# A change to a kernel

A Trainium2 kernel in raw Bass. Each change is traced through the code before it is run; then its result is given, and at the end why.

## The inputs

From the reference program:

~~~python
kernel_name = 'mk_seq_postln_d1_jaxref_r8_d99791'
_drawn_inputs = setup_inputs
def setup_inputs(seed: int=0):
    np.random.seed(seed)
    _w = jnp.asarray
    def _L0_attn_setup():
        import jax, jax.numpy as jnp
        import numpy as np
        D_MODEL = 128
        N_HEADS = 16
        HEAD_DIM = D_MODEL // N_HEADS
        SCALE = HEAD_DIM ** (-0.5)
        MIN_VAL = jnp.finfo(jnp.float32).min
        def _split_heads(y):
            B, T, _ = y.shape
            return y.reshape(B, T, N_HEADS, HEAD_DIM).transpose(0, 2, 1, 3)
        key = jax.random.key(seed)
        ks = jax.random.split(key, 7)
        B, T = (1, 256)
        s = D_MODEL ** (-0.5)
        return {'x': jax.random.normal(ks[0], (B, T, D_MODEL), dtype=jnp.float32), 'Wq': jax.random.normal(ks[1], (D_MODEL, D_MODEL), dtype=jnp.float32) * s, 'Wk1': jax.random.normal(ks[2], (D_MODEL, D_MODEL), dtype=jnp.float32) * s, 'Wk2': jax.random.normal(ks[3], (D_MODEL, D_MODEL), dtype=jnp.float32) * s, 'Wv': jax.random.normal(ks[4], (D_MODEL, D_MODEL), dtype=jnp.float32) * s, 'Wo': jax.random.normal(ks[5], (D_MODEL, D_MODEL), dtype=jnp.float32) * s, 'lambda_logit': jnp.zeros((N_HEADS,), dtype=jnp.float32)}
    _L0_attn_in = _L0_attn_setup()
    def _L0_ffn_setup():
        import jax, jax.numpy as jnp
        import numpy as np
        E = 8
        K = 2
        D = 128
        H = 4 * D
        EPS = 1e-05
        TEMP = 1.5
        key = jax.random.key(seed)
        ks = jax.random.split(key, 6)
        B, T = (2, 256)
        x = jax.random.normal(ks[0], (B, T, D), dtype=jnp.float32)
        gamma = jnp.ones((D,), dtype=jnp.float32)
        beta = jnp.zeros((D,), dtype=jnp.float32)
        router_w = jax.random.normal(ks[1], (E, D), dtype=jnp.float32) * 0.02
        W1 = jax.random.normal(ks[2], (E, D, H), dtype=jnp.float32) * 0.02
        W2 = jax.random.normal(ks[3], (E, H, D), dtype=jnp.float32) * 0.02
        return {'x': x, 'gamma': gamma, 'beta': beta, 'router_w': router_w, 'W1': W1, 'W2': W2}
    _L0_ffn_in = _L0_ffn_setup()
    _d = {'L0_attn_x': _L0_attn_in['x'], 'L0_attn_Wq': _L0_attn_in['Wq'], 'L0_attn_Wk1': _L0_attn_in['Wk1'], 'L0_attn_Wk2': _L0_attn_in['Wk2'], 'L0_attn_Wv': _L0_attn_in['Wv'], 'L0_attn_Wo': _L0_attn_in['Wo'], 'L0_attn_lambda_logit': _L0_attn_in['lambda_logit'], 'L0_ffn_gamma': _L0_ffn_in['gamma'], 'L0_ffn_beta': _L0_ffn_in['beta'], 'L0_ffn_router_w': _L0_ffn_in['router_w'], 'L0_ffn_W1': _L0_ffn_in['W1'], 'L0_ffn_W2': _L0_ffn_in['W2']}
    _x0 = _d['L0_attn_x']
    _d['L0_attn_x'] = jax.random.normal(jax.random.fold_in(jax.random.key(seed), 1), (8, 512, 128), dtype=_x0.dtype)
    del _x0
    return _d
def setup_inputs(seed=0):
    import zlib
    import numpy as np
    out = dict(_drawn_inputs(seed))
    spreads = {'L0_attn_lambda_logit': (0.0, 0.8), 'L0_ffn_gamma': (1.0, 0.6), 'L0_ffn_beta': (0.0, 0.8)}
    factors = {'L0_ffn_router_w': 8.0, 'L0_ffn_W1': 8.0, 'L0_ffn_W2': 8.0}
    for name, (base, spread) in spreads.items():
        noise = np.random.default_rng([zlib.crc32(name.encode()), seed]).standard_normal(out[name].shape)
        drawn = base * np.exp(spread * noise) if base else spread * noise
        out[name] = jnp.asarray(drawn.astype(out[name].dtype))
    for name, factor in factors.items():
        out[name] = (out[name] * factor).astype(out[name].dtype)
    return out
~~~

## The kernel

This version passes the check below. Parts that the changes do not touch are left out, as marked.

~~~python
import concourse.bass as bass
from concourse import mybir
from contextlib import ExitStack
FP32, BF16 = mybir.dt.float32, mybir.dt.bfloat16
INT32, UINT32 = mybir.dt.int32, mybir.dt.uint32
ALU, ACT, AX = mybir.AluOpType, mybir.ActivationFunctionType, mybir.AxisListType
B, T, D = 8, 512, 128
NH, HD = 16, 8
P = 128
NT = T // P
E, F = 8, 512
NF = F // P
TOP = 2
TILES = (TOP * T + E * (P - 1)) // P
CHUNKS = [range(c, min(c + NT, TILES)) for c in range(0, TILES, NT)]
QUAD = 4
NG = NH // QUAD
UNITS = NH * NT
WIDE = 512
STRIP = P // QUAD
# ... lines 21 to 27 left out
LAG_COPY = LAG_TRANS + 1
LAG_ABS = 5
# ... lines 30 to 76 stand in the diff
for _c in range(SLOTS):
# ... lines 78 to 91 stand in the diff
    for name, slot in POST_SLOTS.items():
        put(slot, "post", name)
    for name, slots in (("weights", WEIGHT_SLOTS), ("turn", TURN_SLOTS), ("hidden", HIDDEN_SLOTS),
                        ("expert", EXPERT_SLOTS), ("y_out", Y_OUT_SLOTS), ("scatter", SCATTER_SLOTS),
                        ("gather", GATHER_SLOTS), ("combine", COMBINE_SLOTS)):
        for i, slot in enumerate(slots):
            put(slot, "post", name, i)
    for n, slot in enumerate(PREP_SLOTS):
# ... lines 100 to 112 left out
STACK = 3 * len(WINDOWS) * HD
class Signal:
    def __init__(self, sem, per_batch, step=1, credit=CREDIT):
        self.sem, self.per, self.step, self.credit = sem, per_batch, step, credit
    def after(self, batch, n):
        return max((batch * self.per + n) * self.step + self.credit, 1)
def build(nc, x, wqT, wk1T, wk2T, wvT, woT, lam, gamma, beta, rwT, w12, out):
    ctx = ExitStack()
    with ctx:
        def sb(name, shape, dt=FP32):
            return ctx.enter_context(nc.sbuf_tensor(name, shape, dt))
        def pb(name, shape):
            return ctx.enter_context(nc.psum_tensor(name, shape, FP32))
        signals = []
        def signal(name, per_batch, step=1):
            signals.append(Signal(ctx.enter_context(nc.semaphore(name)), per_batch, step))
            return signals[-1]
        def pool_dma(name, per_batch):
            return Signal(ctx.enter_context(nc.semaphore(name)), per_batch, 16, 0)
# ... lines 132 to 142 stand in the diff
        rw_sb = sb("rw_sb", [P, E])
        before = sb("before", [P, P])
        ones = sb("ones", [P, P])
        place_sb = sb("place_sb", [E, NT, P])
        start_sb = sb("start_sb", [E, NT + 1, E])
        turn_no = sb("turn_no", [1, TILES, E])
        x_in = sb("x_in", [P, NT, D])
# ... lines 150 to 157 stand in the diff
        stack = sb("stack", [STACK, 3, NH, T], BF16)
        neg_max = sb("neg_max", [P, 2, 2, 2])
        sums = sb("sums", [P, 2, UNITS])
        inv_l2 = sb("inv_l2", [P, UNITS])
# ... lines 162 to 165 left out
        diffT = sb("diffT", [P, DIFF_RING, WIDE])
        abs_sum = sb("abs_sum", [P, UNITS])
        guard = sb("guard", [P, UNITS])
        inv_den = sb("inv_den", [P, UNITS])
        denT = sb("denT", [P, T])
# ... lines 171 to 177 stand in the diff
        mv = sb("mv", [P, 2, NT, 2])
        var_eps = sb("var_eps", [P, 3, NT])
        rstd = sb("rstd", [P, 3, NT])
        route_in = sb("route_in", [P, NT, E])
# ... lines 182 to 186 left out
        first = sb("first", [P, 2, NT])
# ... lines 188 to 203 left out
        x1_twice = sb("x1_twice", [P, 2, NT, D])
        acc = sb("acc", [P, NT, D])
        y_out = sb("y_out", [P, NT, D])
        scores = pb("scores", [P, 2, 2, 512])
# ... lines 208 to 214 stand in the diff
        lam_spread = ctx.enter_context(nc.semaphore("lam_spread"))
        lam_exp = ctx.enter_context(nc.semaphore("lam_exp"))
        lam_done = ctx.enter_context(nc.semaphore("lam_done"))
# ... lines 218 to 224 left out
        parts_out = signal("parts_out", sum(PARTS_STORED), 16)
# ... lines 226 to 244 stand in the diff
        expert_psum = signal("expert_psum", len(CHUNKS) + 2 * TILES)
# ... lines 246 to 257 left out
        attnT_done = signal("attnT_done", 1)
# ... lines 259 to 269 left out
        router_exp = signal("router_exp", 1)
# ... lines 271 to 292 left out
        wide = side + [scores[:, i, k, :] for i in range(2) for k in range(2)]
# ... lines 294 to 327 left out
        def chunks(b, stages, slot, lag):
            c = slot - lag
            if c >= 0:
                return [(b, c)] if "attention" in stages else []
            if "trail" in stages or ("attention" in stages and b):
                return [(b - 1, c + SLOTS)]
            return []
        def ring_e(n, c):
            return (n * SLOTS + c) % EXP_RING
# ... lines 337 to 346 stand in the diff
        def task_bank(n, task):
            return wide[bank_of[n, task]] if (n, task) in bank_of else None
        def side_tasks(b, slot, lag=0):
            if slot < lag:
                b, slot = b - 1, slot + SLOTS
            for task, n in side_list(b, slot - lag):
                yield task, n, task_bank(n, task)
        def tiles(ap):
            return ap.rearrange("p (t d) -> p t d", t=NT)
        block = ctx.enter_context(nc.Block())
        @block.sync
        def _(sp):
# ... lines 359 to 411 left out
            def body(b, stages):
                for slot in range(SLOTS):
                    if slot == 0 and b + 1 < B:
                        sp.wait_ge(prep_psum.sem, prep_psum.after(b, 1))
                        sp.dma_start(x_in[:, :, :], rows(x, b + 1)).then_inc(x_loaded.sem, 16)
                    if slot == 0 and 0 <= b - 1 < B:
                        sp.wait_ge(r1_done.sem, r1_done.after(b - 2, 1))
                        sp.dma_start(x_res[:, :, :], rows(x, b - 1)).then_inc(res_loaded.sem, 16)
# ... lines 420 to 425 stand in the diff
                    if b + 1 < B and slot >= STACK_SLOT and slot - STACK_SLOT < NG - 1:
                        stack_part(b + 1, slot - STACK_SLOT)
                    if b + 1 < B and slot == SLOTS - 1:
                        stack_part(b + 1, NG - 1)
            sp.wait_ge(consts_made, CONSTS)
            for i in range(2):
                sp.dma_start(pools(x_sorted[i]), xg[:, :, :]).then_inc(sorted_cleared, 16)
# ... lines 433 to 438 left out
        def _(pool):
            nc.gpsimd.memset(ident[:, :], 0.0).then_inc(consts_made, 1)
            nc.gpsimd.memset(causal_bf[:, :], 0.0).then_inc(consts_made, 1)
            nc.gpsimd.memset(ones_row[:, :], 1.0).then_inc(consts_made, 1)
            nc.gpsimd.memset(minus_half[:, :, :], -0.5).then_inc(consts_made, 1)
# ... lines 444 to 449 stand in the diff
            for k in range(NT):
                nc.gpsimd.memset(place_sb[:, k, :], float(k * P)).then_inc(consts_made, 1)
            nc.gpsimd.memset(start_sb[:, 0:NT, :], float(P)).then_inc(consts_made, 1)
            nc.gpsimd.memset(start_sb[:, NT, :], 1.0).then_inc(consts_made, 1)
            pool.wait_ge(consts_made, CONSTS - 6)
# ... lines 455 to 460 left out
            nc.gpsimd.affine_select(out=start_sb[:, 0:NT, :], in_=start_sb[:, 0:NT, :], compare_op=ALU.is_gt, fill=0.0,
                                    base=0, pattern=[[0, NT], [1, E]], channel_multiplier=-1).then_inc(consts_made, 1)
            nc.gpsimd.affine_select(out=start_sb[:, NT, :], in_=start_sb[:, NT, :], compare_op=ALU.is_ge, fill=0.0,
                                    base=0, pattern=[[1, E]], channel_multiplier=-1).then_inc(consts_made, 1)
            pool.wait_ge(consts_made, CONSTS - 1)
            nc.gpsimd.tensor_copy(ident_bf[:, :], ident[:, :]).then_inc(consts_made, 1)
# ... lines 467 to 491 stand in the diff
                        pool.wait_ge(scaled_done.sem, scaled_done.after(n, SCALED[c + 1]))
                        nc.gpsimd.tensor_tensor(diff[:, ring, :], diff[:, ring, :], exps[:, ring, 0, :], ALU.subtract)\
                            .then_inc(diff_done.sem, 1)
                    for task, n, bank in side_tasks(b, slot, 2 * LAG_SIDE):
# ... lines 496 to 529 left out
                        if name == "norm3":
                            pool.wait_ge(last_moments.sem, last_moments.after(n, 1))
                            nc.gpsimd.tensor_scalar(var_eps[:, 2, :], mv[:, 1, :, 1], EPS, None, ALU.add)\
                                .then_inc(last_eps.sem, 1)
# ... lines 534 to 540 stand in the diff
            act.wait_ge(lam_spread, 1)
            nc.scalar.activation(lam_all[:, :], side[0][:, 0:NH], ACT.Exp, scale=-1.0).then_inc(lam_exp, 1)
            def body(b, stages):
                for slot in range(SLOTS):
                    for k in range(2):
                        for n, c in chunks(b, stages, slot, LAG_EXP):
                            ring = ring_e(n, c)
# ... lines 548 to 550 left out
                            else:
# ... lines 552 to 559 stand in the diff
                        for n, c in chunks(b, stages, slot, LAG_COPY) if k == 0 else ():
                            m, used = earlier(n, c, DIFF_RING)
                            act.wait_ge(trans_done.sem, trans_done.after(n, c + 1))
                            act.wait_ge(pv_done.sem, pv_done.after(m, pv_done_for(used)))
                            nc.scalar.activation(diffT[:, ring_d(n, c), :], trans[:, :], ACT.Copy)\
                                .then_inc(diffT_copied.sem, 1)
                    for task, n, bank in side_tasks(b, slot):
# ... lines 567 to 571 left out
                        if name == "proj":
                            z = task[2]
                            act.wait_ge(psum_of(task).sem, psum_of(task).after(n, psum_count[task]))
                            act.wait_ge(parts_out.sem, parts_out.after(n - 1, sum(PARTS_STORED)))
                            nc.scalar.activation(parts[:, z, 0, :], bank[:, :], ACT.Copy,
                                                 scale=SCALE if z == 0 else 1.0).then_inc(hi_made.sem, 1)
# ... lines 578 to 584 stand in the diff
                            nc.scalar.activation(denT[:, :], bank[:, :], ACT.Copy).then_inc(denT_copied.sem, 1)
                        if name == "xn_T":
                            act.wait_ge(psum_of(task).sem, psum_of(task).after(n, psum_count[task]))
                            act.wait_ge(post_psum.sem, post_psum.after(n - 1, psum_count[("post", "logits")]))
# ... lines 589 to 619 left out
        def _(dve):
            dve.wait_ge(lam_exp, 1)
            nc.vector.tensor_scalar_add(lam_all[:, :], lam_all[:, :], 1.0).then_inc(lam_done, 1)
# ... lines 623 to 629 stand in the diff
                for t in range(NT):
                    nc.vector.bn_stats(stats[:, i, t, :], src[:, t, :])
                nc.vector.drain()
                for t in range(NT):
                    last = nc.vector.bn_aggr(mv[:, i, t, :], stats[:, i, t, :])
                return last
            def normalise(dst, src, i, scale):
                for t in range(NT):
                    last = nc.vector.tensor_scalar(dst[:, t, :], src[:, t, :], mv[:, i, t, 0:1],
# ... lines 639 to 678 left out
            def body(b, stages):
                for slot in range(SLOTS):
# ... lines 681 to 689 left out
                    for task, n, bank in side_tasks(b, slot, LAG_SIDE):
# ... lines 691 to 700 left out
                            nc.vector.tensor_copy(parts[:, z, 1, :], rest[:, :]).then_inc(mid_made.sem, 1)
# ... lines 702 to 716 stand in the diff
                        if name == "out_proj":
# ... lines 718 to 729 left out
                        if name == "logits":
                            dve.wait_ge(psum_of(task).sem, psum_of(task).after(n, psum_count[task]))
                            logits = bank[:, 0:NT * E].rearrange("p (t e) -> p t e", t=NT)
# ... lines 733 to 791 left out
                        if name == "finish":
                            dve.wait_ge(y_stored.sem, y_stored.after(n - 1, 1))
# ... lines 794 to 815 stand in the diff
                                                           scalar=coef[:, i:i + 1], in1=exps[:, ring, 0, :],
                                                           op0=ALU.mult, op1=ALU.subtract).then_inc(diff_dve_done.sem, 1)
                    route(b, stages, slot, 1)
                    for n, c in chunks(b, stages, slot, 0):
                        m, used = earlier(n, c, 2)
# ... lines 821 to 828 stand in the diff
                                    AX.X, ALU.max, negate=True).then_inc(max_done.sem, 1)
                    route(b, stages, slot, 2)
# ... lines 831 to 840 stand in the diff
                        if (c + 1) % (SLOTS // 2) == 0:
                            i = (c + 1) // (SLOTS // 2)
                            half = slice((i - 1) * UNITS // 2, i * UNITS // 2)
                            dve.wait_ge(den_done.sem, den_done.after(n, 2 * i - 1))
# ... lines 845 to 851 stand in the diff
                                v_next[:, :, :].rearrange("p t (h d) -> p t h d", d=HD)[:, :, g:NH:NG, :])
                        last.then_inc(v_copied.sem, 1)
            run(dve, body)
        @block.tensor
        def _(pe):
            pe.wait_ge(weights_in, 9 * 16)
# ... lines 858 to 864 stand in the diff
                    freed, m, k = bank_waits[n, task]
                    pe.wait_ge(freed.sem, freed.after(m, k))
                if name == "x_T":
                    pe.wait_ge(x_loaded.sem, x_loaded.after(n, 1))
                    for t in range(NT):
                        last = nc.tensor.transpose(bank[:, t * P:(t + 1) * P], x_in[:, t, :], ident[:, :])
                if name == "proj":
                    pe.wait_ge(xT_copied.sem, xT_copied.after(n, 1))
                    last = nc.tensor.matmul(bank[:, :], wq_sb[:, task[2], :], xT[:, :], start=True, stop=True)
                if name == "values":
                    pe.wait_ge(xT_copied.sem, xT_copied.after(n, 1))
                    for t in range(NT):
                        last = nc.tensor.matmul(bank[:, t * P:(t + 1) * P], xT[:, t * P:(t + 1) * P], wv_sb[:, :],
# ... lines 878 to 886 stand in the diff
                        last = nc.tensor.matmul(bank[:, t * P:(t + 1) * P], attnT[:, t * P:(t + 1) * P], wo_sb[:, :],
                                                start=True, stop=True)
                if name == "xn_T":
                    pe.wait_ge(xh_done.sem, xh_done.after(n, 1))
                    for t in range(NT):
                        last = nc.tensor.transpose(bank[:, t * P:(t + 1) * P], xh[:, t, :], ident[:, :])
                if name == "logits":
                    pe.wait_ge(xnT_copied.sem, xnT_copied.after(n, 1))
                    for t in range(NT):
                        last = nc.tensor.matmul(bank[:, t * E:(t + 1) * E], xnT[:, t * P:(t + 1) * P], rw_sb[:, :],
                                                start=True, stop=True)
                if name == "count":
                    pe.wait_ge(route_step.sem, route_step.after(n, ROUTE_STEPS - 1))
                    for t in range(NT):
                        last = nc.tensor.matmul(bank[0:E, 0:1], hit[:, 2, t, :], ones[:, 0:1],
# ... lines 902 to 927 left out
                if name == "expert":
                    j = task[2]
                    pe.wait_ge(hidden_done.sem, hidden_done.after(n, j + 1))
                    for f in range(NF):
                        last = nc.tensor.matmul(bank[:, 0:D], hT[:, (n * TILES + j) % 2, f, :],
# ... lines 933 to 935 left out
            def body(b, stages):
                for slot in range(SLOTS):
                    for n, c in chunks(b, stages, slot, 0):
                        g = c // GROUP
                        if c % GROUP == 0:
                            pe.wait_ge(stack_in[g].sem, stack_in[g].after(n, 3 * len(WINDOWS)))
# ... lines 942 to 978 stand in the diff
                        pe.wait_ge(diffT_copied.sem, diffT_copied.after(m, used + 1))
                        for i in range(NT):
                            last = nc.tensor.transpose(trans[:, i * P:(i + 1) * P],
                                                       diff[:, ring_e(n, c), i * P:(i + 1) * P], ident[:, :])
                        last.then_inc(trans_done.sem, 1)
# ... lines 984 to 1006 left out
~~~

## The check

Each version is built for the chip and then run in the instruction-level simulator with its race detector on. The run must end, and the outputs must be finite and agree with the reference within bounds. A version can fail by a data race, a semaphore race, a deadlock, NaN or inf, wrong values, a read of memory that it has not written, or a refusal by the build. The simulator fills memory that was never written with NaN and refuses most reads of bytes that still belong to an earlier tile.

## Change 1, to the kernel above

~~~diff
--- before.py
+++ after.py
@@ -30,47 +30,48 @@
 LAG_DEN = LAG_ABS + 1
 LAG_PV = LAG_COPY + 1
 LAG_SIDE = 1
-EXP_RING, DIFF_RING = 7, 12
-DVE_KINDS = (0,)
-PAIR_CHUNKS = (((3, 0, 0),), ((2, 0, 0), (0, 0, 384)), ((1, 0, 0), (1, 1, 256)), ((3, 1, 0),), ((2, 1, 0), (0, 1, 384)))
-PLACE_OF_TILE = {3: 0, 2: 1, 0: 2, 1: 3}
+EXP_RING, DIFF_RING = 7, 9
+DVE_KINDS = (0, 5)
+HALF = P // 2
+KINDS = 9
+ROWS_OF = (((7, 0, 0),), ((6, 0, 0), (0, 0, 448)), ((5, 0, 0), (1, 0, 384)), ((4, 0, 0), (2, 0, 320)),
+           ((3, 0, 0), (3, 1, 256)),
+           ((7, 1, 0),), ((6, 1, 0), (0, 1, 448)), ((5, 1, 0), (1, 1, 384)), ((4, 1, 0), (2, 1, 320)))
+QUAD_UNITS = [(j, par) for pieces in ROWS_OF for j, par, _ in pieces]
 PAIRS = NH // 2
-KINDS = len(PAIR_CHUNKS)
-SLOTS = PAIRS * KINDS
-GROUP = SLOTS // NG
-SUM_SETS = {1: (0, 3, 1), 2: (3, 8, 4), 4: (4, 7, 1)}
-SUM_SET_OF = (0, 0, 1, 2, 2)
-PV_ORDER = (1, 3, 2, 0)
+SLOTS = NG * KINDS
+GROUP = KINDS
+SUM_SETS = {1: (0, 3), 3: (3, 7), 4: (7, 9), 6: (9, 12), 8: (12, 16)}
+SUM_SET_OF = (0, 0, 1, 1, 2, 3, 3, 4, 4)
+SET_STARTS = (0, 2, 4, 5, 7)
 V_SLOT = 7
-PV_STEPS = ((7, 0, ((1, 0), (1, 1))), (8, 0, ((3, 0), (3, 1))), (9, 0, ((3, 2), (3, 3), (2, 0))),
-            (9, 1, ((2, 1), (2, 2))), (9, 2, ((0, 0),)))
+PV_STEPS = {4: (3,), 5: (7,), 6: (6, 0), 7: (5, 1), 8: (4, 2)}
+PV_STEP_OF = (2, 3, 4, 5, 1, 2, 3, 4, 5)
+KEY_BLOCKS = {7: ((0, 0), (1, 1), (2, 2), (3, 3)), 6: ((0, 0), (1, 1), (2, 2), (3, NT + 2)), 5: ((0, 0), (1, 1), (2, 2)),
+              4: ((0, 0), (1, 1), (2, NT)), 3: ((0, 0), (1, 1)), 2: ((2, NT + 3), (3, 0)), 1: ((3, 0),), 0: ((3, NT + 1),)}
 SIDE = {}
-POST_SLOTS = {"spread": 8, "den_T": 10, "divide": 11, "out_proj": 12, "norms": 17, "xn_T": 21, "logits": 23, "router_exp": 24, "count": 29, "place": 31, "sorted": 43, "norm3": 96, "finish": 98}
-HIDDEN_SLOTS = (45, 47, 49, 51, 53, 55, 59, 60, 64, 66, 68, 70, 72, 74, 76)
-EXPERT_SLOTS = (48, 50, 52, 54, 56, 58, 62, 63, 67, 69, 71, 73, 75, 76, 78)
-WEIGHT_SLOTS = (41, 43, 45, 47, 49, 51, 55, 56, 61, 62, 62, 66, 68, 69, 69)
-TURN_SLOTS = (44, 51, 58, 66)
-Y_OUT_SLOTS = (57, 67, 77, 83)
-SCATTER_SLOTS = (31, 32, 33, 34, 35, 36, 37, 38)
-GATHER_SLOTS = (82, 83, 85, 85, 86, 88, 89, 90)
-COMBINE_SLOTS = (86, 86, 88, 90, 90, 91, 92, 93)
-STACK_SLOT = 31
+POST_SLOTS = {"spread": 8, "den_T": 10, "divide": 11, "out_proj": 12, "norms": 15, "xn_T": 19, "logits": 21, "router_exp": 22, "count": 26, "place": 28, "sorted": 39, "norm3": 86, "finish": 88}
+HIDDEN_SLOTS = (40, 42, 44, 46, 48, 50, 53, 54, 58, 59, 61, 63, 65, 67, 68)
+EXPERT_SLOTS = (43, 45, 47, 49, 50, 52, 56, 57, 60, 62, 64, 66, 68, 68, 70)
+WEIGHT_SLOTS = (37, 39, 40, 42, 44, 46, 50, 50, 55, 56, 56, 59, 61, 62, 62)
+TURN_SLOTS = (40, 46, 52, 59)
+Y_OUT_SLOTS = (51, 60, 69, 75)
+SCATTER_SLOTS = (28, 29, 30, 31, 32, 32, 33, 34)
+GATHER_SLOTS = (74, 75, 76, 76, 77, 79, 80, 81)
+COMBINE_SLOTS = (77, 77, 79, 81, 81, 82, 83, 84)
+STACK_SLOT = 29
 WEIGHTS_AHEAD = 4
 PARTS_SLOT = 4
-PREP_SLOTS = (15, 18, 23, 24, 25)
+PREP_SLOTS = (14, 16, 20, 21, 22)
 def units_of(c):
-    pair, kind = divmod(c, KINDS)
-    first = pair * 2 * NT
-    for t, second, col in PAIR_CHUNKS[kind]:
-        yield t, pair, second, col, first + NT * second + PLACE_OF_TILE[t]
-def head_of(pair, second):
-    return NG * (2 * (pair % 2) + second) + pair // 2
+    g, kind = divmod(c, KINDS)
+    for j, par, col in ROWS_OF[kind]:
+        yield j, 2 * g + par, col, 2 * NT * 2 * g + QUAD_UNITS.index((j, par))
 def reductions(c):
-    kind = c % KINDS
     units = list(units_of(c))
-    if kind == 2:
-        return [(0, 2, 256, units[0][4], NT)]
-    return [(i, 1, (u[0] + 1) * P, u[4], 1) for i, u in enumerate(units)]
+    if c % KINDS == 4:
+        return [(0, 2, (3 + 1) * HALF, units[0][3])]
+    return [(i, 1, (u[0] + 1) * HALF, u[3]) for i, u in enumerate(units)]
 REDUCTIONS = [0]
 EXPS = [0]
 SCALED = [0]
@@ -78,14 +79,13 @@
     REDUCTIONS.append(REDUCTIONS[-1] + len(reductions(_c)))
     EXPS.append(EXPS[-1] + 2 * len(list(units_of(_c))))
     SCALED.append(SCALED[-1] + (0 if _c % KINDS in DVE_KINDS else len(list(units_of(_c)))))
-SETS = PAIRS * len(SUM_SETS)
+SETS = NG * len(SUM_SETS)
 def exps_done(c, k):
     return EXPS[c] + (EXPS[c + 1] - EXPS[c]) * (k + 1) // 2
 def maxima_done(c, k):
     return 2 * REDUCTIONS[c] + (REDUCTIONS[c + 1] - REDUCTIONS[c]) * (k + 1)
 def pv_done_for(c):
-    last = {0: 3, 1: 0, 2: 1, 3: 3, 4: 0}[c % KINDS]
-    return c // GROUP * NT + PV_ORDER.index(last) + 1
+    return c // GROUP * len(PV_STEPS) + PV_STEP_OF[c % KINDS]
 def _place():
     def put(slot, *task):
         SIDE.setdefault(slot, []).append(task)
@@ -132,11 +132,13 @@
         ident = sb("ident", [P, P])
         ident_bf = sb("ident_bf", [P, P], BF16)
         causal_bf = sb("causal_bf", [P, P], BF16)
+        causal_half = sb("causal_half", [P, HALF], BF16)
         ones_row = sb("ones_row", [1, P])
         minus_half = sb("minus_half", [P, 2, NT])
         rank = sb("rank", [P, NT, E])
         lam_row = sb("lam_row", [1, NH])
         lam_all = sb("lam_all", [P, NH])
+        lam_pair = sb("lam_pair", [P, PAIRS])
         gamma_col, beta_col = sb("gamma_col", [P, 1]), sb("beta_col", [P, 1])
         wq_sb = sb("wq_sb", [P, 3, P])
         wv_sb, wo_sb = sb("wv_sb", [P, P]), sb("wo_sb", [P, P])
@@ -150,8 +152,8 @@
         xT = sb("xT", [P, T])
         parts = sb("parts", [P, 3, 3, T], BF16)
         rest = sb("rest", [P, T])
-        v_next = sb("v_next", [P, NT, D])
-        v_sb = sb("v_sb", [P, NT, NH, STRIP])
+        v_next = sb("v_next", [P, 2 * NT, D])
+        v_sb = sb("v_sb", [P, 2 * NT, NH, STRIP])
         scratch = nc.dram_tensor("parts_dram", [3, NH, len(STORED), HD, T], BF16).ap()
         x_sorted = [nc.dram_tensor(f"x_sorted{i}_dram", [TILES * P, D], FP32).ap() for i in range(2)]
         y_dram = [nc.dram_tensor(f"y_sorted{i}_dram", [TILES * P, D], FP32).ap() for i in range(2)]
@@ -171,7 +173,7 @@
         x_res = sb("x_res", [P, NT, D])
         attnT = sb("attnT", [P, T])
         r1 = sb("r1", [P, NT, D])
-        inv_wide = r1[:, :, :].rearrange("p t (h d) -> p t h d", d=HD)
+        inv_wide = r1[:, :, :].rearrange("p t (x g d) -> p (t x) g d", g=NG, d=HD)
         xh = sb("xh", [P, NT, D])
         xnT = sb("xnT", [P, T])
         stats = sb("stats", [P, 2, NT, 6])
@@ -208,7 +210,7 @@
         trans = pb("trans", [P, NT * P])
         heads = pb("heads", [P, T])
         side = [pb(f"side{n}", [P, 512]) for n in range(2)]
-        CONSTS = 20 + E
+        CONSTS = 21 + E
         weights_in = ctx.enter_context(nc.semaphore("weights_in"))
         sorted_cleared = ctx.enter_context(nc.semaphore("sorted_cleared"))
         consts_made = ctx.enter_context(nc.semaphore("consts_made"))
@@ -226,19 +228,20 @@
         stack_in = [signal(f"stack_in{g}", 3 * len(WINDOWS), 16) for g in range(NG)]
         v_evacuated = signal("v_evacuated", 1)
         v_copied = signal("v_copied", 1)
+        v_shifted = signal("v_shifted", 2, 16)
         score_done = signal("score_done", 2 * SLOTS)
         max_done = signal("max_done", 2 * REDUCTIONS[SLOTS])
         exp_done = signal("exp_done", EXPS[SLOTS])
         inv_l2_done = signal("inv_l2_done", SETS)
         lam_l1_done = signal("lam_l1_done", SETS)
         scaled_done = signal("scaled_done", SCALED[SLOTS])
-        diff_done = signal("diff_done", PAIRS * (KINDS - len(DVE_KINDS)))
-        coef_done = signal("coef_done", PAIRS * len(DVE_KINDS))
-        diff_dve_done = signal("diff_dve_done", PAIRS * len(DVE_KINDS))
+        diff_done = signal("diff_done", NG * (KINDS - len(DVE_KINDS)))
+        coef_done = signal("coef_done", NG * len(DVE_KINDS))
+        diff_dve_done = signal("diff_dve_done", NG * len(DVE_KINDS))
         abs_done = signal("abs_done", REDUCTIONS[SLOTS])
         trans_done = signal("trans_done", SLOTS)
         diffT_copied = signal("diffT_copied", SLOTS)
-        pv_done = signal("pv_done", NG * NT)
+        pv_done = signal("pv_done", NG * len(PV_STEPS))
         den_done = signal("den_done", 4)
         res_loaded = signal("res_loaded", 1, 16)
         post_psum = signal("post_psum", 6)
@@ -337,10 +340,10 @@
         def ring_d(n, c):
             return (n * SLOTS + c) % DIFF_RING
         def diff_ready(n, c):
-            pair, kind = divmod(c, KINDS)
+            g, kind = divmod(c, KINDS)
             here = kind in DVE_KINDS
             same = [i for i in range(KINDS) if (i in DVE_KINDS) == here]
-            made, count = (diff_dve_done if here else diff_done), pair * len(same) + sum(i <= kind for i in same)
+            made, count = (diff_dve_done if here else diff_done), g * len(same) + sum(i <= kind for i in same)
             return made.sem, made.after(n, count)
         def earlier(n, c, by):
             return divmod(n * SLOTS + c - by, SLOTS)
@@ -420,6 +423,11 @@
                     for task, n, _ in side_tasks(b, slot):
                         if task[0] == "post":
                             sorted_part(task[1], n, task)
+                    for task, n, _ in side_tasks(b, slot, 2):
+                        if task[1] == "values":
+                            sp.wait_ge(v_evacuated.sem, v_evacuated.after(n, 1))
+                            sp.dma_start(v_next[0:HALF, NT:2 * NT:2, :], v_next[0:HALF, 2:NT, :]).then_inc(v_shifted.sem, 16)
+                            sp.dma_start(v_next[HALF:P, NT + 1:2 * NT:2, :], v_next[0:HALF, 0:2, :]).then_inc(v_shifted.sem, 16)
                     for task, n, _ in side_tasks(b, slot, PARTS_SLOT):
                         if task[1] == "proj":
                             parts_part(n, task[2])
@@ -444,6 +452,7 @@
             for e in range(E):
                 nc.gpsimd.memset(rank[:, :, e:e + 1], float(E - e)).then_inc(consts_made, 1)
             nc.gpsimd.memset(v_sb[:, :, :, :], 0.0).then_inc(consts_made, 1)
+            nc.gpsimd.memset(v_next[:, :, :], 0.0).then_inc(consts_made, 1)
             nc.gpsimd.memset(xg[:, :, :], 0.0).then_inc(consts_made, 1)
             nc.gpsimd.memset(ones[:, :], 1.0).then_inc(consts_made, 1)
             nc.gpsimd.memset(before[:, :], 1.0).then_inc(consts_made, 1)
@@ -467,25 +476,24 @@
             def body(b, stages):
                 for slot in range(SLOTS):
                     for n, c in chunks(b, stages, slot, LAG_DIFF):
-                        pair, kind = divmod(c, KINDS)
+                        g, kind = divmod(c, KINDS)
                         ring = ring_e(n, c)
-                        count = pair * len(SUM_SETS) + SUM_SET_OF[kind] + 1
-                        if kind in (0, 2, 3):
-                            last = [k for k in SUM_SETS if SUM_SET_OF[k] == SUM_SET_OF[kind]][0]
-                            lo, hi, step = SUM_SETS[last]
-                            mine = slice(pair * 2 * NT + lo, pair * 2 * NT + hi, step)
-                            pool.wait_ge(exp_done.sem, exp_done.after(n, EXPS[pair * KINDS + last + 1]))
-                            wide = (hi - lo + step - 1) // step
-                            lam = lam_all[:, head_of(pair, 0):head_of(pair, 1) + 1:NG] if kind == 2 else \
-                                lam_all[:, head_of(pair, kind // 3):head_of(pair, kind // 3) + 1].broadcast_to([P, wide])
+                        count = g * len(SUM_SETS) + SUM_SET_OF[kind] + 1
+                        if kind in SET_STARTS:
+                            last = next(k for k in SUM_SETS if SUM_SET_OF[k] == SUM_SET_OF[kind])
+                            lo, hi = SUM_SETS[last]
+                            mine = slice(4 * NT * g + lo, 4 * NT * g + hi)
+                            pool.wait_ge(exp_done.sem, exp_done.after(n, EXPS[g * KINDS + last + 1]))
+                            p = 2 * g + kind // 5
+                            lam = lam_pair[:, p:p + 2] if kind == 4 else lam_pair[:, p:p + 1].broadcast_to([P, hi - lo])
                             nc.gpsimd.tensor_tensor(lam_l1[:, mine], sums[:, 0, mine], lam, ALU.mult)\
                                 .then_inc(lam_l1_done.sem, 1)
                         if kind in DVE_KINDS:
                             continue
                         pool.wait_ge(lam_l1_done.sem, lam_l1_done.after(n, count))
                         pool.wait_ge(inv_l2_done.sem, inv_l2_done.after(n, count))
-                        for t, _, _, col, i in units_of(c):
-                            w = (t + 1) * P
+                        for j, _, col, i in units_of(c):
+                            w = (j + 1) * HALF
                             nc.gpsimd.tensor_scalar(diff[:, ring, col:col + w], exps[:, ring, 1, col:col + w],
                                                     inv_l2[:, i:i + 1], lam_l1[:, i:i + 1],
                                                     ALU.mult, ALU.mult).then_inc(scaled_done.sem, 1)
@@ -534,7 +542,7 @@
                             pool.wait_ge(last_eps.sem, last_eps.after(n, 1))
                             nc.gpsimd.tensor_tensor(rstd[:, 2, :], var_eps[:, 2, :], minus_half[:, 0, :], ALU.pow)\
                                 .then_inc(last_rstd.sem, 1)
-            pool.wait_ge(lam_done, 2)
+            pool.wait_ge(lam_done, 6)
             run(pool, body)
         @block.scalar
         def _(act):
@@ -552,8 +560,8 @@
                                 act.wait_ge(trans_done.sem, trans_done.after(m, used + 1))
                                 act.wait_ge(abs_done.sem, abs_done.after(m, REDUCTIONS[used + 1]))
                             act.wait_ge(max_done.sem, max_done.after(n, maxima_done(c, k)))
-                            for i, (t, _, _, col, place) in enumerate(units_of(c)):
-                                w = (t + 1) * P
+                            for i, (j, _, col, place) in enumerate(units_of(c)):
+                                w = (j + 1) * HALF
                                 nc.scalar.activation(exps[:, ring, k, col:col + w], scores[:, c % 2, k, col:col + w],
                                                      ACT.Exp, bias=neg_max[:, c % 2, k, i:i + 1],
                                                      accum_out=sums[:, k, place:place + 1]).then_inc(exp_done.sem, 1)
@@ -578,7 +586,7 @@
                         if name == "values":
                             act.wait_ge(psum_of(task).sem, psum_of(task).after(n, psum_count[task]))
                             act.wait_ge(v_copied.sem, v_copied.after(n - 1, 1))
-                            nc.scalar.activation(v_next[:, :, :], tiles(bank[:, :]), ACT.Copy)\
+                            nc.scalar.activation(v_next[:, 0:NT, :], tiles(bank[:, :]), ACT.Copy)\
                                 .then_inc(v_evacuated.sem, 1)
                         if name == "den_T":
                             act.wait_ge(psum_of(task).sem, psum_of(task).after(n, psum_count[task]))
@@ -623,7 +631,16 @@
             dve.wait_ge(lam_done, 1)
             nc.vector.reciprocal(lam_all[:, :], lam_all[:, :]).then_inc(lam_done, 1)
             dve.wait_ge(lam_done, 2)
+            for s in range(2):
+                half = slice(s * HALF, (s + 1) * HALF)
+                nc.vector.tensor_copy(lam_pair[half, :].rearrange("p (g r) -> p r g", r=2),
+                                      lam_all[half, :].rearrange("p (r s g) -> p r s g", r=2, s=2)[:, :, s, :])\
+                    .then_inc(lam_done, 1)
             dve.wait_ge(consts_made, CONSTS)
+            for s in range(2):
+                half = slice(s * HALF, (s + 1) * HALF)
+                nc.vector.tensor_copy(causal_half[half, :], causal_bf[half, half]).then_inc(lam_done, 1)
+            dve.wait_ge(lam_done, 6)
             for j in range(TILES):
                 nc.vector.memset(turn_no[:, j:j + 1, :], float(j))
             def moments(i, src):
@@ -702,15 +719,15 @@
                         if name == "spread":
                             dve.wait_ge(den_done.sem, den_done.after(n, 4))
                             dve.wait_ge(post_psum.sem, post_psum.after(n - 1, psum_count[("post", "den_T")]))
-                            by_head = inv_den[:, :].rearrange("p (g k s) -> p k g s", g=NG, s=NT)
+                            by_unit = inv_den[:, :].rearrange("p (g u) -> p u g", g=NG)
                             for t in range(NT):
                                 last = nc.vector.tensor_copy(
-                                    inv_wide[:, t, :, :].rearrange("p (k g) d -> p k g d", g=NG),
-                                    by_head[:, :, :, PLACE_OF_TILE[t]].unsqueeze(3).broadcast_to([P, QUAD, NG, HD]))
+                                    inv_wide[:, t * NT:(t + 1) * NT, :, :],
+                                    by_unit[:, t * NT:(t + 1) * NT, :].unsqueeze(3).broadcast_to([P, NT, NG, HD]))
                             last.then_inc(inv_spread.sem, 1)
                         if name == "divide":
                             dve.wait_ge(denT_copied.sem, denT_copied.after(n, 1))
-                            dve.wait_ge(pv_done.sem, pv_done.after(n, NG * NT))
+                            dve.wait_ge(pv_done.sem, pv_done.after(n, NG * len(PV_STEPS)))
                             nc.vector.scalar_tensor_tensor(out=attnT[:, :], in0=heads[:, :], scalar=-1.0,
                                                            in1=denT[:, :], op0=ALU.mult, op1=ALU.mult)\
                                 .then_inc(attnT_done.sem, 1)
@@ -794,22 +811,21 @@
                             dve.wait_ge(last_rstd.sem, last_rstd.after(n, 1))
                             normalise(y_out, acc, 1, 2).then_inc(y_done.sem, 1)
                     for n, c in chunks(b, stages, slot, LAG_EXP + 1):
-                        pair, kind = divmod(c, KINDS)
+                        g, kind = divmod(c, KINDS)
                         if kind in SUM_SETS:
-                            lo, hi, step = SUM_SETS[kind]
-                            mine = slice(pair * 2 * NT + lo, pair * 2 * NT + hi, step)
+                            lo, hi = SUM_SETS[kind]
+                            mine = slice(4 * NT * g + lo, 4 * NT * g + hi)
                             dve.wait_ge(exp_done.sem, exp_done.after(n, EXPS[c + 1]))
                             nc.vector.reciprocal(inv_l2[:, mine], sums[:, 1, mine]).then_inc(inv_l2_done.sem, 1)
                     for n, c in chunks(b, stages, slot, LAG_EXP + 2):
-                        pair, kind = divmod(c, KINDS)
+                        g, kind = divmod(c, KINDS)
                         if kind in DVE_KINDS:
-                            (t, _, second, _, i), ring = next(units_of(c)), ring_e(n, c)
-                            h = head_of(pair, second)
-                            count = pair * len(DVE_KINDS) + DVE_KINDS.index(kind) + 1
+                            (_, p, _, i), ring = next(units_of(c)), ring_e(n, c)
+                            count = g * len(DVE_KINDS) + DVE_KINDS.index(kind) + 1
                             dve.wait_ge(exp_done.sem, exp_done.after(n, EXPS[c + 1]))
-                            dve.wait_ge(inv_l2_done.sem, inv_l2_done.after(n, pair * len(SUM_SETS) + SUM_SET_OF[kind] + 1))
+                            dve.wait_ge(inv_l2_done.sem, inv_l2_done.after(n, g * len(SUM_SETS) + SUM_SET_OF[kind] + 1))
                             nc.vector.scalar_tensor_tensor(out=coef[:, i:i + 1], in0=sums[:, 0, i:i + 1],
-                                                           scalar=lam_all[:, h:h + 1], in1=inv_l2[:, i:i + 1],
+                                                           scalar=lam_pair[:, p:p + 1], in1=inv_l2[:, i:i + 1],
                                                            op0=ALU.mult, op1=ALU.mult).then_inc(coef_done.sem, 1)
                             dve.wait_ge(coef_done.sem, coef_done.after(n, count))
                             nc.vector.scalar_tensor_tensor(out=diff[:, ring, :], in0=exps[:, ring, 1, :],
@@ -821,8 +837,8 @@
                         dve.wait_ge(exp_done.sem, exp_done.after(m, EXPS[used + 1]))
                         for k in range(2):
                             dve.wait_ge(score_done.sem, score_done.after(n, 2 * c + k + 1))
-                            for i, many, w, _, _ in reductions(c):
-                                col = PAIR_CHUNKS[c % KINDS][i][2]
+                            for i, many, w, _ in reductions(c):
+                                col = ROWS_OF[c % KINDS][i][2]
                                 nc.vector.tensor_reduce(
                                     neg_max[:, c % 2, k, i:i + many],
                                     scores[:, c % 2, k, col:col + many * w].rearrange("p (i w) -> p i w", w=w),
@@ -831,10 +847,10 @@
                     route(b, stages, slot, 3)
                     for n, c in chunks(b, stages, slot, LAG_ABS):
                         dve.wait_ge(*diff_ready(n, c))
-                        for i, many, w, place, step in reductions(c):
-                            col = PAIR_CHUNKS[c % KINDS][i][2]
+                        for i, many, w, place in reductions(c):
+                            col = ROWS_OF[c % KINDS][i][2]
                             nc.vector.tensor_reduce(
-                                abs_sum[:, place:place + (many - 1) * step + 1:step],
+                                abs_sum[:, place:place + many],
                                 diff[:, ring_e(n, c), col:col + many * w].rearrange("p (i w) -> p i w", w=w),
                                 AX.X, ALU.add, apply_absolute_value=True).then_inc(abs_done.sem, 1)
                     for n, c in chunks(b, stages, slot, LAG_DEN):
@@ -845,7 +861,8 @@
                             nc.vector.reciprocal(inv_den[:, half], guard[:, half]).then_inc(den_done.sem, 1)
                     if slot == V_SLOT and "attention" in stages:
                         dve.wait_ge(v_evacuated.sem, v_evacuated.after(b, 1))
-                        dve.wait_ge(pv_done.sem, pv_done.after(b - 1, NG * NT))
+                        dve.wait_ge(v_shifted.sem, v_shifted.after(b, 2))
+                        dve.wait_ge(pv_done.sem, pv_done.after(b - 1, NG * len(PV_STEPS)))
                         for g in range(NG):
                             last = nc.vector.tensor_copy(
                                 v_sb[:, :, g:NH:NG, g * HD:(g + 1) * HD],
@@ -858,7 +875,7 @@
             pe.wait_ge(consts_made, CONSTS)
             nc.tensor.matmul(side[0][:, 0:NH], ones_row[:, :], lam_row[:, :], start=True, stop=True)\
                 .then_inc(lam_spread, 1)
-            pe.wait_ge(lam_done, 2)
+            pe.wait_ge(lam_done, 6)
             def side_task(task, n, bank):
                 name = task[1]
                 if (n, task) in bank_waits:
@@ -878,9 +895,12 @@
                                                 start=True, stop=True)
                 if name == "den_T":
                     pe.wait_ge(inv_spread.sem, inv_spread.after(n, 1))
-                    for t in range(NT):
-                        last = nc.tensor.transpose(bank[:, t * P:(t + 1) * P],
-                                                   inv_wide[:, t, :, :].rearrange("p h d -> p (h d)"), ident[:, :])
+                    for j in range(2 * NT):
+                        for k in range(QUAD):
+                            half, u = slice(k % 2 * HALF, (k % 2 + 1) * HALF), QUAD_UNITS.index((j, k // 2))
+                            last = nc.tensor.matmul(bank[k * STRIP:(k + 1) * STRIP, j * HALF:(j + 1) * HALF],
+                                                    inv_wide[half, u, :, :].rearrange("p g d -> p (g d)"),
+                                                    ident[half, half], start=True, stop=True, skip_group_check=True)
                 if name == "out_proj":
                     pe.wait_ge(attnT_done.sem, attnT_done.after(n, 1))
                     for t in range(NT):
@@ -942,37 +962,46 @@
                         m, used = earlier(n, c, 2)
                         for k in range(2):
                             pe.wait_ge(exp_done.sem, exp_done.after(m, exps_done(used, k)))
-                            for t, pair, second, col, _ in units_of(c):
-                                w = (t + 1) * P
-                                h = QUAD * g + 2 * (pair % 2) + second
-                                nc.tensor.matmul(scores[:, c % 2, k, col:col + w], stack[:, 0, h, t * P:(t + 1) * P],
-                                                 stack[:, 1 + k, h, 0:w], start=True, stop=False)
-                                last = nc.tensor.matmul(scores[:, c % 2, k, col + w - P:col + w], ident_bf[:, :],
-                                                        causal_bf[:, :], start=False, stop=True)
+                            for j, pair, col, _ in units_of(c):
+                                w = (j + 1) * HALF
+                                for s in range(2):
+                                    rows, h = slice(s * HALF, (s + 1) * HALF), QUAD * g + 2 * (pair % 2) + s
+                                    queries = stack[:, 0, h, j * HALF:(j + 1) * HALF]
+                                    if j == 2:
+                                        nc.tensor.matmul(scores[rows, c % 2, k, col:col + HALF], queries,
+                                                         stack[:, 1 + k, h, P:P + HALF], start=True, stop=False, skip_group_check=True)
+                                        nc.tensor.matmul(scores[rows, c % 2, k, col + HALF:col + w], queries,
+                                                         stack[:, 1 + k, h, 0:P], start=True, stop=True, skip_group_check=True)
+                                    else:
+                                        nc.tensor.matmul(scores[rows, c % 2, k, col:col + w], queries,
+                                                         stack[:, 1 + k, h, 0:w], start=True, stop=False, skip_group_check=True)
+                                own = col if j == 2 else col + w - HALF
+                                last = nc.tensor.matmul(scores[:, c % 2, k, own:own + HALF], ident_bf[:, :],
+                                                        causal_half[:, :], start=False, stop=True, skip_group_check=True)
                             last.then_inc(score_done.sem, 1)
                     for task, n, bank in side_tasks(b, slot):
                         if (n, task) in bank_of:
                             side_task(task, n, bank)
-                    for place, late, pieces in PV_STEPS:
-                        for n, c in chunks(b, stages, slot, LAG_PV + late):
-                            if c % GROUP != place:
-                                continue
-                            g = c // GROUP
-                            if c == PV_STEPS[0][0]:
-                                pe.wait_ge(v_copied.sem, v_copied.after(n, 1))
-                                pe.wait_ge(attnT_done.sem, attnT_done.after(n - 1, 1))
-                            pe.wait_ge(diffT_copied.sem, diffT_copied.after(n, c + 1))
-                            for t, i in pieces:
+                    for n, c in chunks(b, stages, slot, LAG_PV):
+                        if c % GROUP not in PV_STEPS:
+                            continue
+                        g = c // GROUP
+                        if c == 4:
+                            pe.wait_ge(v_copied.sem, v_copied.after(n, 1))
+                            pe.wait_ge(attnT_done.sem, attnT_done.after(n - 1, 1))
+                        pe.wait_ge(diffT_copied.sem, diffT_copied.after(n, c + 1))
+                        for j in PV_STEPS[c % GROUP]:
+                            for at, (block, i) in enumerate(KEY_BLOCKS[j]):
                                 for k in range(QUAD):
-                                    kind = {3: (0, 3), 2: (1, 4), 0: (1, 4), 1: (2, 2)}[t][k % 2]
-                                    source = (2 * g + k // 2) * KINDS + kind
-                                    col = next(x[3] for x in units_of(source) if x[0] == t and x[2] == k % 2) + i * P
+                                    source = next(x for x in range(g * KINDS, (g + 1) * KINDS)
+                                                  if (j, k // 2) in [(u[0], u[1] % 2) for u in units_of(x)])
+                                    col = (block + 2 * (j == 3 and k >= 2)) * P + k % 2 * HALF
                                     last = nc.tensor.matmul(
-                                        heads[k * STRIP:(k + 1) * STRIP, t * P:(t + 1) * P], v_sb[:, i, NG * k + g, :],
-                                        diffT[:, ring_d(n, source), col:col + P],
-                                        start=(c == PV_STEPS[0][0] and i == 0), stop=(g == NG - 1 and i == t), skip_group_check=True)
-                                if i == t:
-                                    last.then_inc(pv_done.sem, 1)
+                                        heads[k * STRIP:(k + 1) * STRIP, j * HALF:(j + 1) * HALF], v_sb[:, i, NG * k + g, :],
+                                        diffT[:, ring_d(n, source), col:col + HALF],
+                                        start=(g == 0 and at == 0), stop=(g == NG - 1 and at == len(KEY_BLOCKS[j]) - 1),
+                                        skip_group_check=True)
+                        last.then_inc(pv_done.sem, 1)
                     for n, c in chunks(b, stages, slot, LAG_TRANS):
                         m, used = earlier(n, c, 1)
                         pe.wait_ge(*diff_ready(n, c))
~~~

### Trace

1. The diff in order.
- Constants: `DIFF_RING` 12 to 9. Units are now 64 query rows of two heads, nine chunk kinds per group, with `QUAD_UNITS` giving 16 units. The side slots, PV tables and sum sets are re-listed.
- Helpers: `units_of`, `reductions`, `SETS`, `pv_done_for`.
- Buffers: new `causal_half` and `lam_pair`; `v_next` and `v_sb` doubled to 8 tiles; `inv_wide` reshaped to 16 units; `CONSTS` plus 1.
- Semaphores: new `v_shifted`; count expressions changed for `diff_done`, `coef_done`, `diff_dve_done`, `pv_done`.
- sync: two DMAs shift V halves.
- gpsimd: memset of `v_next`, lambda operands, half widths, startup wait 6.
- scalar: exp widths; V evacuated into `v_next[:, 0:NT]`.
- vector: `lam_pair`, `causal_half`, spread, divide, reciprocal and coefficient indices, reductions, V copy wait.
- tensor: `den_T` as matmuls, split score matmuls, new PV loop and start flags.

2. Startup. `lam_done` receives 1, 2, two `lam_pair` copies (4), two `causal_half` copies (6). All six increments come from the vector queue. gpsimd and tensor wait for 6, so both new buffers are written before use. Is there a cycle? The tensor queue issues the lambda matmul before its wait for 6, and the vector engine's `CONSTS` wait needs gpsimd memsets, which stand before gpsimd's own wait. No cycle appears. The head order in the `lam_pair` rearrange, (r s g), gives head 8r+4s+g for pair 2g+r, which matches `NG * k + g` with k = 2r+s.

3. V path. Act writes `v_next[:, 0:4]`. sync waits for `v_evacuated` and copies tiles 2,3 (partitions 0-63) to tiles 4,6, and tiles 0,1 to tiles 5,7 (partitions 64-127). The remaining halves come from the memset, counted in `CONSTS`; the tensor engine waits for `CONSTS` before the matmul that act's evacuation needs. The vector copy waits `v_shifted.after(b, 2)`, the full count of both DMAs, so a partial mix of increments cannot pass it. The next evacuation waits for `v_copied`, which follows that wait. Ordered on both sides.

4. Does the key packing match? Unit 6 has 448 columns; block 3 of its chunk holds keys 384-447 in rows 0-63 and unit 0's keys in rows 64-127. `(3, NT + 2)` reads v tile 6, which has tile 3's lower half on top and zeros below. Unit 0 uses tile 5: zeros above, tile 0's lower half below. Unit 2 stands at 320: own keys 128-191 in 320-383, matching `(2, NT + 3)` with tile 7, then keys 0-127 in 384-511, matching `(3, 0)`. The indexing is consistent.

5. Ring of 9. Chunk c+9 has the same kind in the next group. Kind 0 is consumed at PV step 2, and `PV_STEP_OF[0]` is 2; kind 3 feeds units 4 and 2 at step 5, and its entry is 5. The copy waits for exactly those counts. The guard holds.

6. `den_T`: lhsT is `inv_wide[half, u]`, 64 by 32; rhs is 64 by 64; out is 32 by 64. Shapes agree, and starts are 0/64 and 0/32/64/96. Each output quadrant k always sees row half k%2, so no two row tiles write one bank × quadrant. Nothing accumulates there, so repeated starts are harmless.

7. Scores for j = 2, in chunk kind 3, columns 320-511. For each s, the queue issues:
   - `start=True, stop=False` onto 320:384 (own keys);
   - `start=True, stop=True` onto 384:512, same bank, same rows.

   Then `own = col`, and the mask matmul goes onto 320:384 with `start=False`. Is the written bit of 320:384 still set? The Trainium skill's PSUM page states that a starting matmul clears the bits of the whole 2 KiB bank on its written quadrants, not only its own columns. The second start therefore clears the bits of 320:384 and sets only those of 384:512. The mask matmul finds cleared bits and overwrites. The true scores of queries 128-191 against keys 128-191 become the bare mask. The same happens in kind 8, for all heads. For other j there is one start per unit for each s, and their mask follows before any other unit's start, so 320 columns of unit 4 keep their complete sum when unit 2 starts afterwards: bits go, data stay.

   The result is finite: the allowed diagonal entries are the mask's value for permitted keys rather than scores, and the row maximum and sums come from the same data.

8. PV accumulation in `heads`, one bank, 512 columns, quadrant k per head strip. The flags are `start=(g == 0 and at == 0)`. Order at g = 0: c=4 starts j=3, c=5 starts j=7, c=6 starts j=6 then 0, c=7 starts 5 then 1, c=8 starts 4 then 2. Each later start clears the bits of every column in quadrant k. After c=8, only j=2 (columns 128:192) has bits set.

   At g = 1, c=13 issues j=3, at=0 with start False onto 192:256. The bit is clear, so it overwrites. `v_sb[:, i, NG * k + g, :]` carries values only in columns g*8 to g*8+7 and zeros elsewhere, so the strip's rows 0-7, which held group 0's heads, become zero. At=1, g=2 and g=3 then add. Group 0's four heads are lost for all query blocks except j=2.

9. Is that clearing rule truly in force under this check? The removed code starts only with `c == PV_STEPS[0][0] and i == 0`, which is t=1 at c=7; t=3 at c=8 has no start at all. In batch 1 its bits were left set by batch 0, and the result would add onto the old batch unless t=1's start clears the whole bank. The version that passes thus depends on bank-wide clearing, and the new flags break it.

10. Remaining places. Divide waits `NG * 5` PV steps, as produced. The pool's lambda for kind 4 covers places 7 and 8 with pairs 2g and 2g+1; `QUAD_UNITS` puts (3,0) at 7 and (3,1) at 8. Sets (0,3), (3,7), (9,12), (12,16) complete at kinds 1, 3, 6, 8. `reductions` at kind 4 reads two widths of 256 into adjacent places. The names `block` and `rows` are local to the tensor body, where the outer ones are not called in the printed lines. SBUF grows by about 4.3 KiB net; the total cannot be formed from the printed lines.

11. Weighing. Steps 7 and 8 are both certain on every schedule: queue order fixes the starts, no semaphore is involved, and no NaN arises because the overwritten data are finite. The score fault comes first in time; the lost group 0 heads are the larger error. No race, cycle or illegal operand was found in the printed lines. The forecast is that the run ends with finite output that disagrees with the reference.

Verdict before the run: it gives wrong values (chance of passing: 4 in 100).

### Result

The version deadlocked.

~~~text
DeadlockException: Deadlock detected!
simulate(): machine quiescent with 12 timeline(s) still parked — deadlock:
  Core 0: PE waits for DVE, DVE waits for PE.
  Core 0: PE is stuck at I-15891 (EventSemaphore, just before kernel.py:999): attnT_done (Sem161) is 32 and must be >= 33. DVE I-10098 (TensorScalarPtr, kernel.py:731) would add 1, but comes 7 instructions after I-10088, where DVE is stuck; 7 more instructions would add to it.
  Core 0: DVE is stuck at I-10088 (TensorReduce, kernel.py:842): score_done (Sem121) is 126 and must be >= 127. PE I-15912 (Matmult, kernel.py:979) would add 1, but comes 19 instructions after I-15891, where PE is stuck; 481 more instructions would add to it.
  Core 0: ACT is stuck at I-5713 (EventSemaphore, just before kernel.py:572): trans_done (Sem131) is 74 and must be >= 75. PE I-15905 (Matmult, kernel.py:1010) would add 1, but comes
~~~

## Trying a fix

PE waits for `attnT_done` 33; only DVE's divide adds it. PE's `trans_done` stays at 74, which parks ACT; the message is cut there. With the credit likely 32, `score_done` 126 is 94 scores: 72 of batch 0 and chunks 0 to 10 of batch 1. So PE stands in slot 10, where `if c == 4` now waits. DVE, in slot 11, needs chunk 11's scores, but `"divide": 11` plus `LAG_SIDE` puts the divide in slot 12. The old wait stood at chunk 7, three slots later; `c == 4` set the fault off. The divide must precede slot 11's maxima. Listing it at 10 does that and keeps the PV and ring timing. Steps 7 and 8 found two start flags that would still give wrong values; both are mended too.

~~~diff
--- before.py
+++ after.py
@@ -51,5 +51,5 @@
               4: ((0, 0), (1, 1), (2, NT)), 3: ((0, 0), (1, 1)), 2: ((2, NT + 3), (3, 0)), 1: ((3, 0),), 0: ((3, NT + 1),)}
 SIDE = {}
-POST_SLOTS = {"spread": 8, "den_T": 10, "divide": 11, "out_proj": 12, "norms": 15, "xn_T": 19, "logits": 21, "router_exp": 22, "count": 26, "place": 28, "sorted": 39, "norm3": 86, "finish": 88}
+POST_SLOTS = {"spread": 8, "den_T": 10, "divide": 10, "out_proj": 12, "norms": 15, "xn_T": 19, "logits": 21, "router_exp": 22, "count": 26, "place": 28, "sorted": 39, "norm3": 86, "finish": 88}
 HIDDEN_SLOTS = (40, 42, 44, 46, 48, 50, 53, 54, 58, 59, 61, 63, 65, 67, 68)
 EXPERT_SLOTS = (43, 45, 47, 49, 50, 52, 56, 57, 60, 62, 64, 66, 68, 68, 70)
@@ -972,5 +972,5 @@
                                                          stack[:, 1 + k, h, P:P + HALF], start=True, stop=False, skip_group_check=True)
                                         nc.tensor.matmul(scores[rows, c % 2, k, col + HALF:col + w], queries,
-                                                         stack[:, 1 + k, h, 0:P], start=True, stop=True, skip_group_check=True)
+                                                         stack[:, 1 + k, h, 0:P], start=False, stop=True, skip_group_check=True)
                                     else:
                                         nc.tensor.matmul(scores[rows, c % 2, k, col:col + w], queries,
@@ -1000,5 +1000,5 @@
                                         heads[k * STRIP:(k + 1) * STRIP, j * HALF:(j + 1) * HALF], v_sb[:, i, NG * k + g, :],
                                         diffT[:, ring_d(n, source), col:col + HALF],
-                                        start=(g == 0 and at == 0), stop=(g == NG - 1 and at == len(KEY_BLOCKS[j]) - 1),
+                                        start=(c == 4 and at == 0), stop=(g == NG - 1 and at == len(KEY_BLOCKS[j]) - 1),
                                         skip_group_check=True)
                         last.then_inc(pv_done.sem, 1)
~~~

DVE had already passed slot 11's side tasks when it parked, and ACT had passed slot 10's `denT` copy, so the divide's inputs are there and PE is released. One start per strip and batch clears the bank's bits once; later blocks overwrite first and then add. The own-key scores keep their bits for the mask. Remaining risks are a second slot cycle later in the re-listed side work, and left-out lines that place the banks. Chance of passing: 77 in 100.

The patched version passed the check.

The run confirms the three hunks together, not on a chip, and no hunk was tested alone. Moving "divide" cures the cycle: the wait stays, and every width, table and ring of the change is kept. It gives up one slot of slack between the `denT` copy and the division. "The divide must precede slot 11's maxima" holds for this PV timing only; a later first PV step would also break the cycle.

## Why change 1 failed

The rule comes from the code: two in-order instruction streams with crossed waits never move, whatever the data. Before the change the first PV step of a batch came in PE slot 13, one slot after the division. By then PE had issued the chunk 11 scores that DVE needs before it reaches the division, so the waits did not cross. The wait itself is needed, since it protects `heads` from being overwritten before it is read.

A chip would hang too, since the Trainium skill's page on debugging hangs lists unsatisfiable semaphore waits as a cause.

The trace in hindsight. Step 11 reported that "No race, cycle or illegal operand was found in the printed lines", and its forecast that the run ends was false; so was the verdict of wrong values. Step 2 had tested only startup for a cycle, and step 10 checked divide's count, not its slot. No step placed `if c == 4:` beside `"divide": 11`. The unmoved 11 against a first PV chunk moved from 7 to 4 was printed, as were `LAG_COPY = LAG_TRANS + 1`, `LAG_PV = LAG_COPY + 1` and `LAG_SIDE = 1`. The value of `LAG_TRANS` is not printed, but a first PV step three slots earlier called for the comparison.

Steps 7 and 8 look sound by the PSUM page's bank-wide clearing. The patched version has neither fault. Their wrong values were never compared, because the run stopped first; neither fault was run alone. The error was to let them decide the forecast before it was shown that the run reaches its end.

Step 10's growth is 2048 + 8192 + 128 + 32 − 6144 = 4256 bytes, about 4.2 KiB rather than 4.3.

To carry over. When a change to a software pipeline moves a wait of one engine on another, or the work that satisfies it, put the slot of the wait beside the slot of that work, lags included, and check what the producer's queue must first receive from the waiter.
